# Rescheduled closing trips of a software-pipelined Perceiver layer: the order of the last groups' tiles, PE filler counts and the VectorE step table

A Trainium2 kernel in raw Bass, reviewed for correctness before it was run.

## The reference

~~~python
import numpy as np
import jax
import jax.numpy as jnp
def _softmax(x, axis=-1):
    return jax.nn.softmax(x, axis=axis)
def _gelu(x):
    return jax.nn.gelu(x, approximate=True)
def _silu(x):
    return jax.nn.silu(x)
def _sigmoid(x):
    return jax.nn.sigmoid(x)
def _layernorm(x, axis=-1, eps=1e-05):
    m = jnp.mean(x, axis=axis, keepdims=True)
    v = jnp.var(x, axis=axis, keepdims=True)
    return (x - m) / jnp.sqrt(v + eps)
def _scatter_add(tgt, idx, src, axis=0):
    return tgt.at[idx].add(src)
def _segment_sum(src, seg, n):
    return jax.ops.segment_sum(src, seg, n)
kernel_name = 'mk_perceiver_d1_seqx_r4_394631'
def setup_inputs(seed: int=0):
    np.random.seed(seed)
    _w = jnp.asarray
    def _rec_inputs():
        import jax
        import jax.numpy as jnp
        _rk = jax.random.key(seed)
        x = -0.000125 + 0.9999 * jax.random.normal(jax.random.fold_in(_rk, 1), (128, 32, 256), jnp.float32)
        _lenS = 32 - jax.random.randint(jax.random.fold_in(_rk, 7), (128,), 0, max(1, 32 // 4) + 1, jnp.int32)
        _lenS2 = 257 - jax.random.randint(jax.random.fold_in(_rk, 8), (128,), 0, max(1, 257 // 4) + 1, jnp.int32)
        _ctx_768P = jax.random.normal(jax.random.fold_in(_rk, 11), (128, 16, 192), jnp.float32)
        _ctx_768c = jax.random.dirichlet(jax.random.fold_in(_rk, 511), 0.3 * jnp.ones((16,), jnp.float32), (128, 257))
        _ctx_768t = jnp.einsum('bsk,bkd->bsd', _ctx_768c, _ctx_768P)
        _ctx_768t = _ctx_768t * jax.lax.rsqrt(jnp.mean(jnp.square(_ctx_768t)) + 1e-12) * 0.953939
        ctx_768 = 0.00272024 + 0.999456 * (_ctx_768t + 0.3 * jax.random.normal(jax.random.fold_in(_rk, 611), (128, 257, 192), jnp.float32))
        return (x, ctx_768)
    x, ctx_768 = _rec_inputs()
    def _L0_xattn_setup():
        import jax, jax.numpy as jnp
        import numpy as np
        QUERY_DIM = 256
        CONTEXT_DIM = 192
        HEADS = 8
        DIM_HEAD = 64
        INNER = HEADS * DIM_HEAD
        key = jax.random.key(seed)
        ks = jax.random.split(key, 7)
        B, S, L = (8, 1024, 77)
        x = jax.random.normal(ks[0], (B, S, QUERY_DIM), dtype=jnp.float32)
        context = jax.random.normal(ks[1], (B, L, CONTEXT_DIM), dtype=jnp.float32)
        Wq = jax.random.normal(ks[2], (QUERY_DIM, INNER), dtype=jnp.float32) * QUERY_DIM ** (-0.5)
        Wk = jax.random.normal(ks[3], (CONTEXT_DIM, INNER), dtype=jnp.float32) * CONTEXT_DIM ** (-0.5)
        Wv = jax.random.normal(ks[4], (CONTEXT_DIM, INNER), dtype=jnp.float32) * CONTEXT_DIM ** (-0.5)
        Wo = jax.random.normal(ks[5], (INNER, QUERY_DIM), dtype=jnp.float32) * INNER ** (-0.5)
        bo = jax.random.normal(ks[6], (QUERY_DIM,), dtype=jnp.float32) * 0.01
        return {'x': x, 'context': context, 'Wq': Wq, 'Wk': Wk, 'Wv': Wv, 'Wo': Wo, 'bo': bo}
    _L0_xattn_all = _L0_xattn_setup()
    _L0_xattn_in = {k: v for k, v in _L0_xattn_all.items() if k in ('Wq', 'Wk', 'Wv', 'Wo', 'bo')}
    del _L0_xattn_all
    def _L0_attn_setup():
        import jax, jax.numpy as jnp
        import numpy as np
        D = 256
        HS = 64
        H = D // HS
        B, T = (4, 512)
        EPS = 1e-05
        def _reference_tuple_inner(x, ln_g, ln_b, Wx, Ww, bw, Wk, Wv, Wr, Wo):
            Bb, Tt, C = x.shape
            nh, hs = (C // HS, HS)
            mu = x.mean(-1, keepdims=True)
            var = x.var(-1, keepdims=True)
            xn = (x - mu) / jnp.sqrt(var + EPS) * ln_g + ln_b
            w = jax.nn.sigmoid(xn @ Wx @ Ww + bw).reshape(Bb, Tt, nh, hs)
            k = (xn @ Wk).reshape(Bb, Tt, nh, hs)
            v = (xn @ Wv).reshape(Bb, Tt, nh, hs)
            r = jax.nn.sigmoid(xn @ Wr).reshape(Bb, Tt, nh, hs)
            def step(state, inp):
                kt, vt, wt, rt = inp
                state = (1.0 - wt)[..., None] * state + kt[..., None] * vt[..., None, :]
                out = jnp.einsum('bhd,bhde->bhe', rt, state)
                return (state, out)
            init = jnp.zeros((Bb, nh, hs, hs), x.dtype)
            tm = lambda a: jnp.moveaxis(a, 1, 0)
            state, outs = jax.lax.scan(step, init, (tm(k), tm(v), tm(w), tm(r)))
            y = jnp.moveaxis(outs, 0, 1).reshape(Bb, Tt, C) @ Wo
            return (y, state)
        key = jax.random.key(seed)
        ks = jax.random.split(key, 8)
        s = 1.0 / np.sqrt(D)
        mk = lambda k: jax.random.normal(k, (D, D), jnp.float32) * s
        return {'x': jax.random.normal(ks[0], (B, T, D), jnp.float32), 'ln_g': jnp.ones((D,), jnp.float32), 'ln_b': jnp.zeros((D,), jnp.float32), 'Wx': mk(ks[1]), 'Ww': mk(ks[2]), 'bw': jnp.zeros((D,), jnp.float32), 'Wk': mk(ks[3]), 'Wv': mk(ks[4]), 'Wr': mk(ks[5]), 'Wo': mk(ks[6])}
    _L0_attn_all = _L0_attn_setup()
    _L0_attn_in = {k: v for k, v in _L0_attn_all.items() if k in ('ln_g', 'ln_b', 'Wx', 'Ww', 'bw', 'Wk', 'Wv', 'Wr', 'Wo')}
    del _L0_attn_all
    def _L0_ffn_setup():
        import jax, jax.numpy as jnp
        import numpy as np
        D_MODEL, D_FF, RANK = (256, 1024, 64)
        B, S = (4, 1024)
        key = jax.random.key(seed)
        ks = jax.random.split(key, 7)
        return {'x': jax.random.normal(ks[0], (B, S, D_MODEL), dtype=jnp.float32), 'U1': jax.random.normal(ks[1], (D_MODEL, RANK), dtype=jnp.float32) * 0.02, 'V1': jax.random.normal(ks[2], (RANK, D_FF), dtype=jnp.float32) * 0.02, 'b1': jnp.zeros((D_FF,), dtype=jnp.float32), 'U2': jax.random.normal(ks[3], (D_FF, RANK), dtype=jnp.float32) * 0.02, 'V2': jax.random.normal(ks[4], (RANK, D_MODEL), dtype=jnp.float32) * 0.02, 'b2': jnp.zeros((D_MODEL,), dtype=jnp.float32)}
    _L0_ffn_all = _L0_ffn_setup()
    _L0_ffn_in = {k: v for k, v in _L0_ffn_all.items() if k in ('U1', 'V1', 'b1', 'U2', 'V2', 'b2')}
    del _L0_ffn_all
    return {'x': x, 'ctx_768': ctx_768, 'L0_xattn_Wq': _L0_xattn_in['Wq'], 'L0_xattn_Wk': _L0_xattn_in['Wk'], 'L0_xattn_Wv': _L0_xattn_in['Wv'], 'L0_xattn_Wo': _L0_xattn_in['Wo'], 'L0_xattn_bo': _L0_xattn_in['bo'], 'L0_attn_ln_g': _L0_attn_in['ln_g'], 'L0_attn_ln_b': _L0_attn_in['ln_b'], 'L0_attn_Wx': _L0_attn_in['Wx'], 'L0_attn_Ww': _L0_attn_in['Ww'], 'L0_attn_bw': _L0_attn_in['bw'], 'L0_attn_Wk': _L0_attn_in['Wk'], 'L0_attn_Wv': _L0_attn_in['Wv'], 'L0_attn_Wr': _L0_attn_in['Wr'], 'L0_attn_Wo': _L0_attn_in['Wo'], 'L0_ffn_U1': _L0_ffn_in['U1'], 'L0_ffn_V1': _L0_ffn_in['V1'], 'L0_ffn_b1': _L0_ffn_in['b1'], 'L0_ffn_U2': _L0_ffn_in['U2'], 'L0_ffn_V2': _L0_ffn_in['V2'], 'L0_ffn_b2': _L0_ffn_in['b2']}
def reference(x, ctx_768, L0_xattn_Wq, L0_xattn_Wk, L0_xattn_Wv, L0_xattn_Wo, L0_xattn_bo, L0_attn_ln_g, L0_attn_ln_b, L0_attn_Wx, L0_attn_Ww, L0_attn_bw, L0_attn_Wk, L0_attn_Wv, L0_attn_Wr, L0_attn_Wo, L0_ffn_U1, L0_ffn_V1, L0_ffn_b1, L0_ffn_U2, L0_ffn_V2, L0_ffn_b2):
    import jax
    import jax.numpy as jnp
    def _L0_xattn_ref(x, context, Wq, Wk, Wv, Wo, bo):
        import jax, jax.numpy as jnp
        import numpy as np
        QUERY_DIM = 256
        CONTEXT_DIM = 192
        HEADS = 8
        DIM_HEAD = 64
        INNER = HEADS * DIM_HEAD
        B, S, _ = x.shape
        L = context.shape[1]
        scale = DIM_HEAD ** (-0.5)
        q = (x @ Wq).reshape(B, S, HEADS, DIM_HEAD).transpose(0, 2, 1, 3)
        k = (context @ Wk).reshape(B, L, HEADS, DIM_HEAD).transpose(0, 2, 1, 3)
        v = (context @ Wv).reshape(B, L, HEADS, DIM_HEAD).transpose(0, 2, 1, 3)
        attn = jnp.einsum('bhsd,bhld->bhsl', q, k) * scale
        attn = jax.nn.softmax(attn, axis=-1)
        out = jnp.einsum('bhsl,bhld->bhsd', attn, v)
        out = out.transpose(0, 2, 1, 3).reshape(B, S, INNER)
        return out @ Wo + bo
    def _L0_attn_ref(x, ln_g, ln_b, Wx, Ww, bw, Wk, Wv, Wr, Wo):
        import jax, jax.numpy as jnp
        import numpy as np
        D = 256
        HS = 64
        H = D // HS
        B, T = (4, 512)
        EPS = 1e-05
        def _reference_tuple_inner(x, ln_g, ln_b, Wx, Ww, bw, Wk, Wv, Wr, Wo):
            Bb, Tt, C = x.shape
            nh, hs = (C // HS, HS)
            mu = x.mean(-1, keepdims=True)
            var = x.var(-1, keepdims=True)
            xn = (x - mu) / jnp.sqrt(var + EPS) * ln_g + ln_b
            w = jax.nn.sigmoid(xn @ Wx @ Ww + bw).reshape(Bb, Tt, nh, hs)
            k = (xn @ Wk).reshape(Bb, Tt, nh, hs)
            v = (xn @ Wv).reshape(Bb, Tt, nh, hs)
            r = jax.nn.sigmoid(xn @ Wr).reshape(Bb, Tt, nh, hs)
            def step(state, inp):
                kt, vt, wt, rt = inp
                state = (1.0 - wt)[..., None] * state + kt[..., None] * vt[..., None, :]
                out = jnp.einsum('bhd,bhde->bhe', rt, state)
                return (state, out)
            init = jnp.zeros((Bb, nh, hs, hs), x.dtype)
            tm = lambda a: jnp.moveaxis(a, 1, 0)
            state, outs = jax.lax.scan(step, init, (tm(k), tm(v), tm(w), tm(r)))
            y = jnp.moveaxis(outs, 0, 1).reshape(Bb, Tt, C) @ Wo
            return (y, state)
        return _reference_tuple_inner(x, ln_g, ln_b, Wx, Ww, bw, Wk, Wv, Wr, Wo)[0]
    def _L0_ffn_ref(x, U1, V1, b1, U2, V2, b2):
        import jax, jax.numpy as jnp
        import numpy as np
        D_MODEL, D_FF, RANK = (256, 1024, 64)
        B, S = (4, 1024)
        P = jnp.einsum('bsd,dr->bsr', x, U1)
        H = jax.nn.gelu(jnp.einsum('bsr,rf->bsf', P, V1) + b1)
        Q = jnp.einsum('bsf,fr->bsr', H, U2)
        return jnp.einsum('bsr,rd->bsd', Q, V2) + b2
    x = x + _L0_xattn_ref(_layernorm(x, axis=-1), ctx_768, L0_xattn_Wq, L0_xattn_Wk, L0_xattn_Wv, L0_xattn_Wo, L0_xattn_bo)
    x = x + _L0_attn_ref(_layernorm(x, axis=-1), L0_attn_ln_g, L0_attn_ln_b, L0_attn_Wx, L0_attn_Ww, L0_attn_bw, L0_attn_Wk, L0_attn_Wv, L0_attn_Wr, L0_attn_Wo)
    x = x + _L0_ffn_ref(_layernorm(x, axis=-1), L0_ffn_U1, L0_ffn_V1, L0_ffn_b1, L0_ffn_U2, L0_ffn_V2, L0_ffn_b2)
    return x
_drawn_inputs = setup_inputs
def setup_inputs(seed=0):
    import zlib
    import numpy as np
    out = dict(_drawn_inputs(seed))
    spreads = {'L0_attn_ln_g': (1.0, 0.2),
     'L0_attn_ln_b': (0.0, 0.1),
     'L0_attn_bw': (0.0, 0.1),
     'L0_ffn_b1': (0.0, 0.8),
     'L0_ffn_b2': (0.0, 1.48)}
    factors = {'L0_xattn_bo': 3.958,
     'L0_ffn_U1': 8.0,
     'L0_ffn_V1': 8.0,
     'L0_ffn_U2': 8.0,
     'L0_ffn_V2': 8.0}
    for name, (base, spread) in spreads.items():
        noise = np.random.default_rng([zlib.crc32(name.encode()), seed]).standard_normal(out[name].shape)
        drawn = base * np.exp(spread * noise) if base else spread * noise
        out[name] = jnp.asarray(drawn.astype(out[name].dtype))
    for name, factor in factors.items():
        out[name] = (out[name] * factor).astype(out[name].dtype)
    return out
~~~

## The kernel before

This version passed the check below.

Parts that the change does not touch are left out, as marked.

~~~python
from contextlib import ExitStack
import concourse.bass as bass
import concourse.mybir as mybir
import numpy as np
F32 = mybir.dt.float32
F32R = mybir.dt.float32r
U8 = mybir.dt.uint8
ACT = mybir.ActivationFunctionType
ALU = mybir.AluOpType
AX = mybir.AxisListType
B, S, D = 128, 32, 256
L, C = 257, 192
H, DH = 8, 64
INNER = H * DH
F, R = 1024, 64
G = 8
NG = B // G
T = G * S
P = 128
LP = L + 1
LT = 2
SCALE = DH ** -0.5
EPS = 1e-5
A_MIN = 2.0 ** -25
BLK = 8
NB = S // BLK
RING = 3
BANKS = 4
PREP, HERE, POST, FFN, END = 1, 0, -1, -2, -3
FILL1 = [["Sq", "Qf", "WV"], ["O2"], [], ["Qa0"], ["Qa1"], ["Qb"], [], ["Sp", "H0", "H2"]]
FILL2 = [[], ["Y3", "Y1", "XT"], ["Y2", "XT2", "q0", "q2"], ["z", "q1", "q3", "XT3"], ["k"], ["r"], ["Pf", "v"],
         ["TP"]]
NEXT, OLD, OLDER = NG - 1, NG - 2, NG - 3
ENDING = {(NG, 0): [("Sq", OLD), ("WV", NEXT), ("Qf", OLDER)], (NG, 1): [("O2", OLD), ("Y3", OLDER), ("Y1", NEXT)],
          (NG, 2): [("Y2", OLD), ("XT2", NEXT)], (NG, 3): [("z", NEXT)], (NG, 4): [("k", NEXT), ("XT3", OLD)],
          (NG, 5): [("r", NEXT), ("Pf", OLD)], (NG, 6): [("v", NEXT), ("H0", OLD)],
          (NG, 7): [("H2", OLD), ("Qf", OLD), ("Sp", NEXT)],
          (NG + 1, 0): [("Sq", NEXT), ("Y3", OLD), ("O2", NEXT)], (NG + 1, 2): [("Y2", NEXT)],
          (NG + 1, 3): [("XT3", NEXT)], (NG + 1, 4): [("Pf", NEXT)], (NG + 1, 5): [("H0", NEXT)],
          (NG + 1, 7): [("H2", NEXT), ("Qf", NEXT), ("Y3", NEXT)]}
BEGINNING = {1: ["XT"], 2: ["q0", "q2", "q1", "q3"], 3: ["Qa0"], 5: ["Qa1"], 6: ["Qb"]}
BUSY = {("Y2", OLD): 4, ("XT2", NEXT): 5, ("H2", OLD): 2, ("Y3", OLD): 1, ("O2", NEXT): 3, ("Y2", NEXT): 9,
        ("XT3", NEXT): 1, ("Pf", NEXT): 1, ("H2", NEXT): 3, ("Qf", NEXT): 1}
TILES = {"WV": ["WV0", "WV1"]}
for pair in ("H0 H1", "H2 H3"):
    TILES[pair.split()[0]] = pair.split()
TILES.update({n: [n + "e", n + "o"] for n in ("Qa0", "Qa1", "Qb")})
TILES.update({"Sp": ["S0", "S1"], "Sq": ["S2", "S3"]})
SHIFT = {"XT": PREP, "TP": HERE}
SHIFT.update({f"q{p}": PREP for p in range(4)})
SHIFT.update({n: PREP for n in ("Qa0", "Qa1", "Qb")})
SHIFT.update({n: POST for n in "WV Y1 XT2 z k r v Sp".split()})
SHIFT.update({n: FFN for n in "Sq O2 Y2 XT3 Pf H0 H2".split()})
SHIFT.update({n: END for n in ("Qf", "Y3")})
FIRST, LAST = -1, NG + 1
def fills(i, b):
    parts = []
    if i >= NG:
        return [ENDING.get((i, b), []), []]
    if i == FIRST:
        return [[(n, 0) for n in BEGINNING.get(b, [])], []]
    for table in (FILL1, FILL2):
        part = [(n, i + SHIFT[n]) for n in table[b] if 0 <= i + SHIFT[n] < NG]
        parts.append(part)
    if i == 0 and b == 2:
        parts[0].append(("VT", 0))
    if i == 0 and b == 4:
        parts[1].append(("WZ", 0))
    return parts
def bank_table():
    table = {}
    for i in range(FIRST, LAST + 1):
        for b in range(G):
            for part in fills(i, b):
                for name, g in part:
                    for n in TILES.get(name, [name]):
                        k = len(table)
                        table[n, g] = (k % BANKS, k // BANKS + 1)
    return table
BANK = bank_table()
HATS = 7
DECAYS = 5
class Chain:
    def __init__(self, engine, sem):
        self.engine, self.sem, self.k = engine, sem, 0
    def sign(self, instruction):
        instruction.then_inc(self.sem, 1)
        self.k += 1
        return self.k
    def need(self, k):
        self.engine.wait_ge(self.sem, k)
    def link(self, instruction):
        self.need(self.sign(instruction))
def build(nc, a, out):
    with ExitStack() as ctx:
        def sb(name, shape, dt=F32):
            return ctx.enter_context(nc.sbuf_tensor(name, shape, dt))
        def ps(name, shape):
            return ctx.enter_context(nc.psum_tensor(name, shape, F32))
        def sem(name):
            return ctx.enter_context(nc.semaphore(name))
        wq_h, wq_l = (sb(n, [P, 2, INNER], F32R) for n in ("wq_h", "wq_l"))
        wk = sb("wk", [P, 4, C])
        wv_w = sb("wv", [P, 2, H, DH])
        wo_h, wo_l = (sb(n, [P, 4, D], F32R) for n in ("wo_h", "wo_l"))
        w2_h, w2_l = (sb(n, [P, 3, 2, D], F32R) for n in ("w2_h", "w2_l"))
        wz_h, wz_l = (sb(n, [P, 2, D], F32R) for n in ("wz_h", "wz_l"))
        wo2_h, wo2_l = (sb(n, [P, 2, D], F32R) for n in ("wo2_h", "wo2_l"))
        u1, u2 = sb("u1", [P, 2, 2 * R]), sb("u2", [P, 8, R])
        v1, v2 = sb("v1", [P, F]), sb("v2", [P, D])
        bo, b2 = sb("bo", [P, D]), sb("b2", [P, D])
        vecs = sb("vecs", [P, 14])
        ident = sb("ident", [P, P])
        mask = sb("mask", [P, P], U8)
        head = sb("head", [P, 2, 2, H])
        same = sb("same", [P, G])
        diag = sb("diag", [P, S])
        raw_t = [sb(f"raw_t{i}", [P, 2, LP]) for i in range(RING)]
        raw_n = [sb(f"raw_n{i}", [P, LT, C]) for i in range(RING)]
        probs = [sb(f"probs{i}", [P, 2, LP]) for i in range(2)]
        pt = sb("pt", [P, LT, 256])
        nmax, rsum, rinv = sb("nmax", [P, 2]), sb("rsum", [P, 2]), sb("rinv", [P, 2])
        qk = [sb(f"qk{i}", [P, G, 256 + P]) for i in range(2)]
        pc = sb("pc", [P, H + H // 2, T])
        ptm = [sb(f"ptm{i}", [P, 2, 2, G, H]) for i in range(2)]
        psp = sb("psp", [P, G, S])
        vsp = sb("vsp", [P, INNER])
        xin, xn0 = sb("xin", [P, 2, D]), sb("xn0", [P, 2, D])
        xt1_h, xt1_l = (sb(n, [P, 2, T], F32R) for n in ("xt1_h", "xt1_l"))
        qs = sb("qs", [P, 4, T])
        stats, mv = sb("stats", [P, 3, 2, 6]), sb("mv", [P, 3, 2, 2])
        ve, rstd, half = sb("ve", [P, 3, 2]), sb("rstd", [P, 3, 2]), sb("half", [P, 2])
        warm = sb("warm", [P, 2])
        o_h, o_l = (sb(n, [P, 4, T], F32R) for n in ("o_h", "o_l"))
        xb = sb("xb", [P, 2, D])
        x12 = [sb(f"x12_{i}", [P, 2, D]) for i in range(2)]
        xn1, xt2 = sb("xn1", [P, 2, D]), sb("xt2", [P, 2, T])
        xt2_h, xt2_l = (sb(n, [P, 2, T], F32R) for n in ("xt2_h", "xt2_l"))
        at, kt, rt_, vt = (sb(n, [P, 2, T]) for n in ("at", "kt", "rt", "vt"))
        su, inv = sb("su", [P, 2 * T]), sb("inv", [P, 2 * T])
        tot, itot, pr = sb("tot", [P, T // 2]), sb("itot", [P, T // 4]), sb("pr", [P, T // 4, 4])
        wb, cf = sb("wb", [P, T // 16, NB]), sb("cf", [P, T // 16, 9])
        ke, rhat = sb("ke", [P, 2 * T]), sb("rhat", [P, 2 * T])
        khat = sb("khat", [P, NB * (2 * T + BLK)])
        s2 = sb("s2", [P, 8, P])
        o2_h, o2_l = (sb(n, [P, 2, T], F32R) for n in ("o2_h", "o2_l"))
        xn2, xt3 = sb("xn2", [P, 2, D]), sb("xt3", [P, 2, T])
        pf, qf = sb("pf", [P, T]), sb("qf", [P, T])
        hid = sb("hid", [P, 8, T])
        ob = sb("ob", [P, 2, D])
        wxt_raw, ww_raw, tail_t = hid[:, 0:2], hid[:, 2:4], hid[:, 4].rearrange("p (c b) -> p c b", c=2)
        vt_all = hid[:, 5:7].rearrange("p c t -> p (c t)")
        raw_w = qk[1][:].rearrange("p b s -> p (b s)")
        w2_raw, wo_raw, wo2_raw = raw_w[:, 0:1536], raw_w[:, 1536:2560], raw_w[:, 2560:3072]
        wq_raw = khat[:, 0:1024]
        mask_raw, bw_raw = hid[:, 7, 0:P], hid[:, 7, P:P + 2]
        scores = ps("scores", [P, 2, 512])
        ptp = ps("ptp", [P, LT, 256])
# ... lines 159 to 170 left out
        s = {n: sem(n) for n in names}
        x_v = a["x"].rearrange("(g t p) d -> g p t d", g=NG, p=P)
        out_v = out.rearrange("(g t p) d -> g p t d", g=NG, p=P)
        ctxt_v, ctxn_v = a["ctx_t"], a["ctx_n"]
        scratch = nc.dram_tensor("tail_values", [B, INNER], F32, kind="Internal").ap()
        SMALL = [(mask_raw, a["mask"]), (bw_raw, a["bw"]), (head[:], a["head"]), (same[:], a["same"]),
                 (diag[:], a["diag"]), (vecs[:, 0:2], a["ln_g"]), (vecs[:, 2:4], a["ln_b"]),
                 (vecs[:, 6:14], a["b1"])]
        WEIGHTS = [(wv_w[:], a["wv"]), (tail_t, a["ctx_tail"]), (bo[:], a["bo"]), (wo_raw, a["wo"].rearrange("p c d -> p (c d)")),
# ... lines 180 to 182 left out
        W_S, W_B = 16 * len(SMALL), 16 * len(WEIGHTS)
        block = ctx.enter_context(nc.Block())
        @block.sync
        def _(sp):
# ... lines 187 to 198 left out
            def load_xb(g):
                if g > 0:
                    bank, k = BANK["Y1", g - 1]
                    sp.wait_ge(bank_drained[bank], k)
                sp.dma_start(xb[:], x_v[g]).then_inc(xb_in, 16)
            def load_tail_values(g):
                if g == 0:
                    sp.wait_ge(s["zeros_ready"], 1)
                    sp.wait_ge(vt_out, 16)
                else:
                    bank, k = BANK["WV1", g - 1]
                    sp.wait_ge(bank_filled[bank], k)
# ... lines 211 to 215 left out
            def store(g):
                bank, k = BANK["Y3", g]
                sp.wait_ge(bank_drained[bank], k)
                sp.dma_start(out_v[g], ob[:]).then_inc(out_done, 16)
# ... lines 220 to 230 left out
            for i in range(0, LAST + 2):
                for b in range(G):
                    n = i * G + b
                    if b == 2 and 0 <= i - 3 < NG:
                        store(i - 3)
                    if b == 2 and i < NG:
                        load_xb(i)
                    if b == 5 and i < NG:
                        load_tail_values(i)
                    if b == 0 and 3 <= i + 2 < NG:
                        load_x(i + 2)
                    if n + RING < B:
                        load_t(n + RING)
                        load_n(n + RING)
            sp.wait_ge(out_done, 16 * NG)
        @block.tensor
        def _(pe):
# ... lines 248 to 264 left out
            def turn(name, g):
                x_, ready = {"XT": (xn0, "xn0_ready"), "XT2": (xn1, "xn1_ready"), "XT3": (xn2, "xn2_ready")}[name]
                out_ = tile(name, g)
                pe.wait_ge(s[ready], g + 1)
# ... lines 269 to 382 left out
            def y1(g):
                out_ = tile("Y1", g)
                drained("WV1", g)
                if g == 0:
                    pe.wait_ge(s["weights_ready"], 1)
                for t in range(2):
                    t_ = slice(t * P, (t + 1) * P)
                    last = terms(out_[:, t], [((o_h[:, p, t_], o_l[:, p, t_]), (wo_h[:, p], wo_l[:, p]))
                                              for p in range(4)])
                done("Y1", g, last)
            def project(name, g):
                w_h, w_l = {"z": (wz_h, wz_l), "k": (w2_h[:, 0], w2_l[:, 0]), "r": (w2_h[:, 2], w2_l[:, 2])}[name]
# ... lines 395 to 427 left out
            def o2_(g):
                out_ = tile("O2", g)
                drained("S3", g)
                drained("v", g)
                for j in range(8):
                    t, h = j // 4, j % 4
                    r0 = 64 * (h % 2)
                    last = mm(out_[r0:r0 + 64, h // 2, t * P:(t + 1) * P], vt[:, t, h * 64:(h + 1) * 64], s2[:, j],
                              start=True, stop=True)
                done("O2", g, last)
            def y2(g):
                out_ = tile("Y2", g)
                drained("O2", g)
                for t in range(2):
                    t_ = slice(t * P, (t + 1) * P)
                    last = terms(out_[:, t], [((o2_h[:, c, t_], o2_l[:, c, t_]), (wo2_h[:, c], wo2_l[:, c]))
                                              for c in range(2)])
                done("Y2", g, last)
            def pf_(g):
                out_ = tile("Pf", g)
                drained("XT3", g)
                for c in range(2):
                    last = mm(out_[:, 0], u1[:, c], xt3[:, c], start=c == 0, stop=c == 1)
                done("Pf", g, last)
            def hidden(i, g):
                even, odd = tile(f"H{i}", g), tile(f"H{i + 1}", g)
                drained("Pf", g)
                for c in range(2):
                    f = (2 * i + 2 * c) * P
# ... lines 457 to 460 left out
            def qf_(g):
                out_ = tile("Qf", g)
                drained("H3", g)
                for c in range(8):
                    r0 = 64 * (c % 2)
                    last = mm(out_[r0:r0 + 64, 0], u2[:, c], hid[:, c], start=c < 2, stop=c > 5)
                done("Qf", g, last)
            def y3(g):
                out_ = tile("Y3", g)
                drained("Qf", g)
                for t in range(2):
                    last = mm(out_[:, t], qf[:, t * P:(t + 1) * P], v2[:], start=True, stop=True)
                done("Y3", g, last)
            steps = {"WV": wv, "Y1": y1, "v": v, "O2": o2_, "Y2": y2, "Pf": pf_, "Qf": qf_, "Y3": y3,
                     "TP": turn_tails, "VT": lambda g: tail_values(), "WZ": lambda g: wz_product()}
            for n in ("XT", "XT2", "XT3"):
                steps[n] = lambda g, n=n: turn(n, g)
            for n in "zkr":
                steps[n] = lambda g, n=n: project(n, g)
            for i in range(4):
                steps[f"q{i}"] = lambda g, i=i: q(i, g)
            steps["Sp"], steps["Sq"] = lambda g: s_tiles(0, g), lambda g: s_tiles(1, g)
            for j in range(2):
                steps[f"Qa{j}"] = lambda g, j=j: qk_wide(j, g)
# ... lines 485 to 492 left out
            for i in range(FIRST, LAST + 1):
                for b in range(G):
# ... lines 495 to 500 left out
                    for name, g in before:
                        steps[name](g)
                        if (name, g) in BUSY:
                            stay_busy(BUSY[name, g])
                    if 0 <= n < B:
                        pv(n)
# ... lines 507 to 509 left out
        def _(act):
# ... lines 511 to 533 left out
            def step(name, g):
                if name in ("Y1", "Y2", "Y3", "TP") or name[0] == "S":
                    return
                for n in TILES.get(name, [name]):
                    t = wait_tile(n, g)
                    if n == "XT":
                        go(xt1_h[:], t[:], ACT.Copy).then_inc(s["xt1_h_ready"], 1)
                    elif n == "XT2":
                        for c in range(2):
                            last = go(xt2[:, c], t[:, c], ACT.Identity, scale=vecs[:, c:c + 1],
                                      bias=vecs[:, 2 + c:3 + c])
                        drain(n, g, last)
                        bank, k = BANK["XT2", g]
                        act.wait_ge(bank_drained[bank], k)
                        go(xt2_h[:], xt2[:], ACT.Copy).then_inc(s["xt2_h_ready"], 1)
                    elif n == "XT3":
                        drain(n, g, go(xt3[:], t[:], ACT.Copy))
                    elif n[0] == "q":
                        drain(n, g, go(qs[:, int(n[1])], t[:, 0], ACT.Copy, scale=SCALE))
                    elif n[:2] in ("Qa", "Qb"):
                        of_batch = "p k (b s) -> p k b s"
                        if n[1] == "a":
                            h = 2 * int(n[2]) + (n[3] == "o")
                            to = qk[g % 2][:, :, 0:256].rearrange("p b (k h s) -> p k h b s", k=2, s=S)[:, :, h]
                        else:
                            to = qk[g % 2][:, :, 256:384].rearrange("p b (j o s) -> p o j b s", o=2, s=S)                                [:, int(n[2] == "o")]
                        drain(n, g, go(to, t[:].rearrange(of_batch, b=G), ACT.Copy))
                    elif n[:2] == "WV":
                        go(o_h[:, 2 * int(n[2]):2 * int(n[2]) + 2], t[:], ACT.Copy).then_inc(s["o_h_ready"], 1)
                    elif n == "VT":
# ... lines 564 to 576 left out
                    elif n == "v":
                        drain(n, g, go(vt[:], t[:], ACT.Copy))
                    elif n == "O2":
                        go(o2_h[:], t[:], ACT.Copy).then_inc(s["o2_h_ready"], 1)
                    elif n == "Pf":
                        drain(n, g, go(pf[:], t[:, 0], ACT.Copy))
                    elif n[0] == "H":
# ... lines 584 to 587 left out
                        drain(n, g, last)
                    elif n == "Qf":
                        drain(n, g, go(qf[:], t[:, 0], ACT.Copy))
            act.dma_start(wq_raw, a["wq"].rearrange("p c d -> p (c d)")).then_inc(wq_in, 16)
# ... lines 592 to 620 left out
        def _(dve):
# ... lines 622 to 634 left out
            def norm_stats(x, ln):
# ... lines 636 to 640 left out
                link(last)
                v_.tensor_scalar(ve[:, ln], mv[:, ln, :, 1], EPS * EPS / (1.0 + EPS) if ln == 1 else EPS, None,
                                 ALU.add).then_inc(s[f"var{ln}_ready"], 1)
            def norm_apply(x, ln, g, xn_):
# ... lines 645 to 658 left out
                                 rinv[:].rearrange("p (r o) -> p r o", o=1).to_broadcast([P, 2, L]),
                                 ALU.mult).then_inc(s["probs_ready"], 1)
            a4, su4, inv4 = (x.rearrange("p (n j) -> p n j", j=4)
                             for x in (at[:].rearrange("p c t -> p (c t)"), su[:], inv[:]))
            tot1 = tot[:].rearrange("p (n o) -> p n o", o=1)
            halves = tot[:].rearrange("p (m h) -> p m h", h=2)
            firsts = tot[:].rearrange("p (n q h) -> p n q h", q=NB, h=2)[:, :, :, 0]
            def decay(g, k, instruction):
                instruction.then_inc(s["dec_ready"], 1)
            def decayed(g, k):
                dve.wait_ge(s["dec_ready"], DECAYS * g + k)
            by_half = "p (m h j) -> p m h j"
            def step(n, g):
                if n == "ln0":
                    dve.wait_ge(x_in, 16 * (g + 1))
                    norm_stats(xin, 0)
                elif n == "xn0":
                    if g > 0:
                        bank, k = BANK["XT", g - 1]
                        dve.wait_ge(bank_filled[bank], k)
                    norm_apply(xin, 0, g, xn0)
                elif n == "xn1":
                    norm_apply(x12[g % 2], 1, g, xn1)
                elif n == "xn2":
                    norm_apply(x12[g % 2], 2, g, xn2)
                elif n == "XT":
                    t = wait_tile(n, g)
                    dve.wait_ge(s["xt1_h_ready"], g + 1)
                    drain(n, g, v_.tensor_tensor(xt1_l[:], t[:], xt1_h[:].bitcast(F32), ALU.subtract))
                elif n == "XT2":
                    dve.wait_ge(s["xt2_h_ready"], g + 1)
                    v_.tensor_tensor(xt2_l[:], xt2[:], xt2_h[:].bitcast(F32), ALU.subtract)\
                        .then_inc(s["xt2_l_ready"], 1)
                elif n[:2] == "WV":
                    j = int(n[2])
                    t = wait_tile(n, g)
                    dve.wait_ge(s["o_h_ready"], 2 * g + j + 1)
                    j_ = slice(2 * j, 2 * j + 2)
                    drain(n, g, v_.tensor_tensor(o_l[:, j_], t[:], o_h[:, j_].bitcast(F32), ALU.subtract))
                elif n == "O2":
                    t = wait_tile(n, g)
                    dve.wait_ge(s["o2_h_ready"], g + 1)
                    drain(n, g, v_.tensor_tensor(o2_l[:], t[:], o2_h[:].bitcast(F32), ALU.subtract))
                elif n == "WZ":
                    t = wait_tile(n, g)
                    dve.wait_ge(s["wz_h_ready"], 1)
                    drain(n, g, v_.tensor_tensor(wz_l[:], t[:], wz_h[:].bitcast(F32), ALU.subtract))
                elif n == "psp":
                    t = wait_tile("TP", g)
                    drain("TP", g, v_.tensor_tensor(
                        psp[:], t[:, 0:1, 0:S].to_broadcast([P, G, S]),
                        same[:].rearrange("p (b o) -> p b o", o=1).to_broadcast([P, G, S]), ALU.mult))
                elif n == "Y1":
                    dve.wait_ge(s["xb_ready"], g + 1)
                    t = wait_tile(n, g)
                    drain(n, g, v_.tensor_tensor(x12[g % 2][:], t[:], xb[:], ALU.add))
                    drained("Y1", g)
                    norm_stats(x12[g % 2], 1)
                elif n == "Y2":
                    t = wait_tile(n, g)
                    drain(n, g, v_.tensor_tensor(x12[g % 2][:], t[:], x12[g % 2][:], ALU.add))
                    drained("Y2", g)
                    norm_stats(x12[g % 2], 2)
                elif n == "Y3":
                    dve.wait_ge(s["ob_ready"], g + 1)
                    t = wait_tile(n, g)
                    drain(n, g, v_.tensor_tensor(ob[:], t[:], ob[:], ALU.add))
                elif n[0] == "S":
                    t = wait_tile(n, g)
                    c, e = int(n[1]) // 2, int(n[1]) % 2
                    drain(n, g, v_.copy_predicated(s2[:, 2 * c + e:2 * c + e + 5:4],
                                                   mask[:].rearrange("p (o q) -> p o q", o=1).to_broadcast([P, 2, P]),
                                                   t[:, 0].rearrange("p (t q) -> p t q", t=2)))
                elif n == "su":
                    drained("z", g)
                    link(v_.tensor_scalar(su4[:, :, 2:3], a4[:, :, 3:4], A_MIN, None, ALU.max))
                    link(v_.scalar_tensor_tensor(su4[:, :, 1:2], a4[:, :, 2:3], A_MIN, su4[:, :, 2:3], ALU.max,
                                                 ALU.mult))
                    decay(g, 1, v_.scalar_tensor_tensor(su4[:, :, 0:1], a4[:, :, 1:2], A_MIN, su4[:, :, 1:2],
                                                        ALU.max, ALU.mult))
                    decayed(g, 1)
                    decay(g, 2, v_.scalar_tensor_tensor(tot1, a4[:, :, 0:1], A_MIN, su4[:, :, 0:1], ALU.max,
                                                        ALU.mult))
                elif n[0] == "i":
                    j = int(n[1])
                    marks[n] = sign(v_.reciprocal(inv4[:, :, j:j + 1], su4[:, :, j:j + 1]))
                elif n == "ti":
                    decayed(g, 2)
                    decay(g, 3, v_.reciprocal(itot[:].rearrange("p (m o) -> p m o", o=1), halves[:, :, 1:2]))
                elif n == "pr":
                    need(marks["i2"])
                    decay(g, 5, v_.tensor_tensor(pr[:], inv[:].rearrange("p (m h j) -> p m h j", h=2, j=4)[:, :, 1],
                                                 halves[:, :, 1:2].to_broadcast([P, T // 4, 4]), ALU.mult))
                elif n == "rh":
                    drained("r", g)
                    decayed(g, 5)
                    for h, factor in enumerate((inv[:].rearrange(by_half, h=2, j=4)[:, :, 0], pr[:])):
                        v_.scalar_tensor_tensor(rhat[:].rearrange(by_half, h=2, j=4)[:, :, h],
                                                rt_[:].rearrange("p c t -> p (c t)").rearrange(by_half, h=2, j=4)
                                                [:, :, h], 1.0, factor, ALU.add, ALU.mult)\
                            .then_inc(s["rhat_ready"], 1)
                elif n == "cf":
                    v_.tensor_copy(cf[:, :, 0:9:4], firsts[:, :, 1:NB])
                    link(v_.tensor_tensor(wb[:].rearrange("p n (q o) -> p (n q) o", o=1), halves[:, :, 0:1],
                                          halves[:, :, 1:2], ALU.mult))
                    link(v_.tensor_tensor(cf[:, :, 3:8:4], wb[:, :, 1:3], firsts[:, :, 2:4], ALU.mult))
                    decay(g, 4, v_.tensor_tensor(cf[:, :, 6:7], wb[:, :, 1:2], cf[:, :, 7:8], ALU.mult))
            GAPS = [[["psp-1"], [], ["S2-2", "S3-2", "WV0-1", "WV1-1"]],
                    [[], [], ["O2-2", "Y3-3", "Y1-1"]],
                    [["XT+1", "xn1-1"], [], []],
                    [["Y2-2"], ["XT2-1", "xn2-2"], []],
                    [[], ["su-1"], ["ti-1", "i0-1"]],
                    [[], ["cf-1"], ["i1-1"]],
                    [["i2-1", "pr-1"], [], ["rh-1", "ln0+2"]],
                    [[], ["S0-1", "S1-1"], ["xn0+2"]]]
            def gap(i, b, k):
                for item in GAPS[b][k]:
                    n, g = item[:-2], i + int(item[-2:])
                    if 0 <= g < NG:
                        step(n, g)
            v_.memset(half[:], -0.5).then_inc(s["half_ready"], 1)
            step("ln0", 0)
            step("xn0", 0)
            def split(raw, hi, lo, then=None):
                link(v_.tensor_copy(hi, raw))
                last = v_.tensor_tensor(lo, raw, hi.bitcast(F32), ALU.subtract)
                if then is not None:
                    last.then_inc(then, 1)
            def constants():
                dve.wait_ge(s["wq_ready"], 1)
                v_.memset(vsp[:], 0.0).then_inc(s["zeros_ready"], 1)
                v_.memset(s2[:], 0.0)
                v_.memset(su[:], 1.0)
                v_.memset(inv[:], 1.0)
                v_.memset(khat[:], 0.0)
                dve.wait_ge(small_in, W_S)
                v_.tensor_copy(mask[:], mask_raw)
                v_.tensor_scalar(vecs[:, 4:6], bw_raw, 0.5, None, ALU.mult)
                v_.tensor_scalar(vecs[:, 0:2], vecs[:, 0:2], (1.0 + EPS) ** -0.5, None, ALU.mult)\
                    .then_inc(s["small_ready"], 1)
                dve.wait_ge(s["small_ready"], 1)
            whole, of_three = "p c d -> p (c d)", "p w c d -> p (w c d)"
            w2_parts = [x[:].rearrange(of_three) for x in (w2_h, w2_l)]
            dve.wait_ge(wq_in, 16)
            split(wq_raw, wq_h[:].rearrange(whole), wq_l[:].rearrange(whole), s["wq_ready"])
            for i in range(FIRST, LAST + 2):
                for b in range(G):
                    n = i * G + b
                    gap(i, b, 0)
                    if 0 <= n + 1 < B:
                        nmaxs(n + 1)
                    gap(i, b, 1)
                    if 0 <= n + 1 < B:
                        norm_probs(n + 1)
                    gap(i, b, 2)
                    if (i, b) == (FIRST, 3):
                        constants()
                    if (i, b) == (0, 0):
                        dve.wait_ge(wb_in, W_B)
                        split(w2_raw[:, 0:1024], *(x[:, 0:1024] for x in w2_parts))
                    if (i, b) == (0, 1):
                        split(wo_raw, wo_h[:].rearrange(whole), wo_l[:].rearrange(whole))
                    if (i, b) == (0, 2):
                        split(w2_raw[:, 1024:1536], *(x[:, 1024:1536] for x in w2_parts))
                        link(v_.tensor_scalar(wo2_raw, wo2_raw, 0.5, None, ALU.mult))
                        split(wo2_raw, wo2_h[:].rearrange(whole), wo2_l[:].rearrange(whole), s["weights_ready"])
                    if (i, b) == (0, 5):
                        step("WZ", 0)
        @block.gpsimd
        def _(pool):
            p_ = nc.gpsimd
            def drained(name, g):
                bank, k = BANK[name, g]
                pool.wait_ge(bank_drained[bank], k)
            def tail_column(n):
                g, b = n // G, n % G
                pool.wait_ge(s["probs_ready"], n + 1)
                if b == 0 and g > 1:
                    bank, k = BANK["TP", g - 2]
                    pool.wait_ge(bank_filled[bank], k)
                p_.tensor_tensor(ptm[g % 2][:, :, :, b],
                                 probs[n % 2][:, :, L - 1:L].rearrange("p r (o u) -> p r o u", o=1)
                                 .to_broadcast([P, 2, 2, H]), head[:], ALU.mult).then_inc(s["ptm_ready"], 1)
            def hat(n, g):
                done, decays = HATS * g, DECAYS * g
                own = khat[:].rearrange("p (q s) -> p q s", q=NB)[:, :, 0:2 * T]\
                    .rearrange("p q (n i) -> p q n i", i=S)
                of_block = "p (n q h j) -> p q n h j"
                k_, su_ = (x.rearrange(of_block, q=NB, h=2, j=4)
                           for x in (kt[:].rearrange("p c t -> p (c t)"), su[:]))
                by_half = "p (m h j) -> p m h j"
                if n == "k0":
                    drained("k", g)
                    pool.wait_ge(s["dec_ready"], decays + 1)
                    i = p_.tensor_tensor(own[:, :, :, 0:4], k_[:, :, :, 0], su_[:, :, :, 0], ALU.mult)
                elif n == "k1":
                    i = p_.tensor_tensor(ke[:].rearrange(by_half, h=2, j=4)[:, :, 1],
                                         kt[:].rearrange("p c t -> p (c t)").rearrange(by_half, h=2, j=4)[:, :, 1],
                                         su[:].rearrange(by_half, h=2, j=4)[:, :, 1], ALU.mult)
                elif n == "k2":
                    pool.wait_ge(s["dec_ready"], decays + 3)
                    pool.wait_ge(s["hat_ready"], done + 2)
                    i = p_.tensor_tensor(own[:, :, :, 4:8], ke[:].rearrange(of_block, q=NB, h=2, j=4)[:, :, :, 1],
                                         itot[:].rearrange("p (n q o) -> p q n o", q=NB, o=1)
                                         .to_broadcast([P, NB, T // 16, 4]), ALU.mult)
                elif n == "k3":
                    pool.wait_ge(s["hat_ready"], done + 1)
                    i = p_.tensor_tensor(ke[:].rearrange(of_block, q=NB, h=2, j=4)[:, :, :, 0], own[:, :, :, 0:4],
                                         tot[:].rearrange("p (n q h) -> p q n h", q=NB, h=2)[:, :, :, 1:2]
                                         .to_broadcast([P, NB, T // 16, 4]), ALU.mult)
                elif n[0] == "x":
                    q = int(n[1])
                    pool.wait_ge(s["dec_ready"], decays + 4)
                    pool.wait_ge(s["hat_ready"], done + 4)
                    n_blocks = "p (n i) -> p n i"
                    i = p_.tensor_tensor(
                        khat[:, q * 2 * T:(q + 1) * 2 * T].rearrange(n_blocks, i=S)[:, :, 0:q * BLK]
                        .rearrange("p n (b e) -> p n b e", e=BLK),
                        ke[:].rearrange(n_blocks, i=S)[:, :, 0:q * BLK].rearrange("p n (b e) -> p n b e", e=BLK),
                        cf[:, :, 3 * q - 3:4 * q - 3].rearrange("p n (b o) -> p n b o", o=1)
                        .to_broadcast([P, T // 16, q, BLK]), ALU.mult)
                i.then_inc(s["hat_ready"], 1)
            def rows(x):
                return x[:].rearrange("p (o d) -> p o d", o=1).to_broadcast([P, 2, D])
            def residual(g):
                if g == 0:
                    pool.wait_ge(wb_in, W_B)
                pool.wait_ge(xb_in, 16 * (g + 1))
                p_.tensor_tensor(xb[:], xb[:], rows(bo), ALU.add).then_inc(s["xb_ready"], 1)
            def residual2(g):
                drained("Y2", g)
                if g > 0:
                    pool.wait_ge(out_done, 16 * g)
# ... lines 892 to 895 left out
            STEPS = [[[], []], [[], ["ln1-1"]], [[], []], [["ln2-2"], []], [[], ["xb+0"]],
                     [["k0-1", "k1-1"], ["k2-1", "k3-1", "x1-1", "x2-1", "x3-1"]], [[], []],
                     [["ln0+2"], ["ob-2"]]]
            def part(i, b, k):
                for item in STEPS[b][k]:
                    name, g = item[:-2], i + int(item[-2:])
                    if 0 <= g < NG:
                        if name[:2] == "ln":
                            rstds(int(name[2]), g)
                        elif name == "xb":
                            residual(g)
                        elif name == "ob":
                            residual2(g)
                        else:
                            hat(name, g)
            pool.wait_ge(s["half_ready"], 1)
# ... lines 912 to 926 left out
def kernel(x, ctx_768, L0_xattn_Wq, L0_xattn_Wk, L0_xattn_Wv, L0_xattn_Wo, L0_xattn_bo, L0_attn_ln_g,
# ... lines 928 to 969 left out
    a = {n: nc.dram_tensor(f"in_{n}", v.shape, mybir.dt.from_np(v.dtype), kind="ExternalInput").ap()
         for n, v in arrays.items()}
    out = nc.dram_tensor("out", (B * S, D), F32, kind="ExternalOutput").ap()
# ... lines 973 to 976 left out
~~~

## The change

The last two trips have no new batches to overlap with, so their critical path ends in the chain from O2 through Y2, XT3, Pf, H and Qf to Y3. The change moves the non-urgent `Qf` and `Y3` of the older groups later, behind urgent tiles such as `Y1`, `O2` and `Y2`. It gives VectorE a separate step table, `AT_END`, for trips `i >= NG`, in which `Y3` is drained in block 3 instead of ahead of `Y1`. The `stay_busy` counts are refitted so that TensorE stays occupied in the new gaps.

~~~diff
--- before.py
+++ after.py
@@ -30,18 +30,18 @@
 FILL1 = [["Sq", "Qf", "WV"], ["O2"], [], ["Qa0"], ["Qa1"], ["Qb"], [], ["Sp", "H0", "H2"]]
 FILL2 = [[], ["Y3", "Y1", "XT"], ["Y2", "XT2", "q0", "q2"], ["z", "q1", "q3", "XT3"], ["k"], ["r"], ["Pf", "v"],
          ["TP"]]
 NEXT, OLD, OLDER = NG - 1, NG - 2, NG - 3
-ENDING = {(NG, 0): [("Sq", OLD), ("WV", NEXT), ("Qf", OLDER)], (NG, 1): [("O2", OLD), ("Y3", OLDER), ("Y1", NEXT)],
-          (NG, 2): [("Y2", OLD), ("XT2", NEXT)], (NG, 3): [("z", NEXT)], (NG, 4): [("k", NEXT), ("XT3", OLD)],
-          (NG, 5): [("r", NEXT), ("Pf", OLD)], (NG, 6): [("v", NEXT), ("H0", OLD)],
-          (NG, 7): [("H2", OLD), ("Qf", OLD), ("Sp", NEXT)],
-          (NG + 1, 0): [("Sq", NEXT), ("Y3", OLD), ("O2", NEXT)], (NG + 1, 2): [("Y2", NEXT)],
-          (NG + 1, 3): [("XT3", NEXT)], (NG + 1, 4): [("Pf", NEXT)], (NG + 1, 5): [("H0", NEXT)],
-          (NG + 1, 7): [("H2", NEXT), ("Qf", NEXT), ("Y3", NEXT)]}
+ENDING = {(NG, 0): [("Sq", OLD), ("WV", NEXT)], (NG, 1): [("O2", OLD), ("Y1", NEXT)],
+          (NG, 2): [("Y2", OLD), ("Qf", OLDER), ("XT2", NEXT)], (NG, 3): [("Y3", OLDER), ("z", NEXT)],
+          (NG, 4): [("k", NEXT), ("XT3", OLD)], (NG, 5): [("r", NEXT), ("Pf", OLD)],
+          (NG, 6): [("v", NEXT), ("H0", OLD)], (NG, 7): [("H2", OLD), ("Sp", NEXT)],
+          (NG + 1, 0): [("Sq", NEXT), ("O2", NEXT)], (NG + 1, 1): [("Qf", OLD), ("Y2", NEXT)],
+          (NG + 1, 2): [("Y3", OLD)], (NG + 1, 3): [("XT3", NEXT)], (NG + 1, 4): [("Pf", NEXT)],
+          (NG + 1, 5): [("H0", NEXT)], (NG + 1, 7): [("H2", NEXT), ("Qf", NEXT), ("Y3", NEXT)]}
 BEGINNING = {1: ["XT"], 2: ["q0", "q2", "q1", "q3"], 3: ["Qa0"], 5: ["Qa1"], 6: ["Qb"]}
-BUSY = {("Y2", OLD): 4, ("XT2", NEXT): 5, ("H2", OLD): 2, ("Y3", OLD): 1, ("O2", NEXT): 3, ("Y2", NEXT): 9,
-        ("XT3", NEXT): 1, ("Pf", NEXT): 1, ("H2", NEXT): 3, ("Qf", NEXT): 1}
+BUSY = {("Qf", OLDER): 5, ("Y3", OLDER): 8, ("H2", OLD): 2, ("O2", NEXT): 1, ("Y3", OLD): 15,
+        ("XT3", NEXT): 4, ("Pf", NEXT): 2, ("H2", NEXT): 9, ("Qf", NEXT): 2}
 TILES = {"WV": ["WV0", "WV1"]}
 for pair in ("H0 H1", "H2 H3"):
     TILES[pair.split()[0]] = pair.split()
 TILES.update({n: [n + "e", n + "o"] for n in ("Qa0", "Qa1", "Qb")})
@@ -770,10 +770,13 @@
                     [[], ["su-1"], ["ti-1", "i0-1"]],
                     [[], ["cf-1"], ["i1-1"]],
                     [["i2-1", "pr-1"], [], ["rh-1", "ln0+2"]],
                     [[], ["S0-1", "S1-1"], ["xn0+2"]]]
+            AT_END = [list(x) for x in GAPS]
+            AT_END[1] = [[], [], ["O2-2", "Y1-1"]]
+            AT_END[3] = GAPS[3][:2] + [["Y3-3"]]
             def gap(i, b, k):
-                for item in GAPS[b][k]:
+                for item in (AT_END if i >= NG else GAPS)[b][k]:
                     n, g = item[:-2], i + int(item[-2:])
                     if 0 <= g < NG:
                         step(n, g)
             v_.memset(half[:], -0.5).then_inc(s["half_ready"], 1)
~~~

## The check

The check is the build for the chip, then a run in the instruction-level simulator with its race detector on. The run must end, and the outputs must be finite and agree with the reference within bounds. The ways it can end:

A. it passes
B. a data race: two accesses to the same memory (SBUF, PSUM or DRAM) that nothing orders, a PSUM bank conflict among them
C. a semaphore race: a wait that different increments can meet, or an increment or clear that is not ordered with a wait and can change what the wait sees
D. deadlock or hang: instructions wait on each other for ever, whether the build finds the cycle, the simulator stops, or the run times out
E. NaN or inf turns up in an output or on the way
F. wrong values: finite, but they differ from the reference by more than the check allows
G. a read of memory that was never written or still holds another tile's data, or an access out of bounds
H. the build refuses the kernel: no space, an operand or instruction that the hardware rules do not allow, or a check of the builder such as low-precision accumulation
I. the chip stops the program with an error

## The review, before the run

With NG = 16, OLDER, OLD and NEXT are groups 13, 14 and 15. Only trips 16 to 18 change.

**Completeness.** Old and new `ENDING` hold the same tiles, once each. VectorE drains Y3 13 at (16,3), Y3 14 at (17,3) and Y3 15 at (18,3). Its loop runs to `LAST + 1` = 18, so none is lost.

**Banks.** `bank_table` is rebuilt from the same lists, so tile j reuses the bank of tile j-4. Counting from (16,0), the order is S2, S3, WV0, WV1, O2 14, Y1 15, Y2 14, Qf 13, XT2 15, Y3 13, z, k, XT3 14, r.
- Y3 13 follows Y1 15 in its bank, and r follows Y3 13. VectorE drains Y3 13 before it reaches `su`, so neither stalls for ever.
- In trip 17, H1 15 follows Y3 14, which VectorE drains in block 3 after xn2 15. That needs only Y2 15 and the Pool's `ln2`.
- No cycle appears.

**Output path.** `ob` for 14 waits for `out_done` at 16*14, which needs store 13 and hence Y3 13, drained at (16,3). `ob` for 15 waits for store 14, which needs Y3 14, drained at (17,3). Both are reachable, and `ob_ready` counts match.

**Single buffers.**
- `hid`: Qf 13 precedes H0 14, and Qf 14 precedes H0 15, on both TensorE and ScalarE.
- `qf`: Y3 13 precedes Qf 14 on TensorE, and ScalarE waits for the Qf 14 tile before overwriting.
- `o2_h`, `o2_l`, `xn2`, `vt` and `s2` keep their old order of reader before next writer.

**`stay_busy`.** The first filler still comes in block (16,2), after the last `pv`. The body is not shown, but later positions add no earlier access.

**x12, the place that deserves the least trust.** It has two copies, indexed by `g % 2`, so groups 13 and 15 share `x12[1]`. VectorE overwrites it in the Y1 step for 15: `v_.tensor_tensor(x12[g % 2][:], t[:], xb[:], ALU.add)`. GpSimd's `residual2(13)` waits for Y2 13 and builds `ob`, evidently from `x12[1]`. It runs as `ob-2` in block (15,7).

In the regular table the entry is `["O2-2", "Y3-3", "Y1-1"]`. Y3 for g-2 executes `dve.wait_ge(s["ob_ready"], g + 1)` just before Y1 for g. That wait was the only thing proving that GpSimd had finished reading the old `x12` copy. In the old ending, Y3 13 waited for `ob_ready` 14 and Y1 15 came next.

`AT_END[1]` is `["O2-2", "Y1-1"]`, and the Y3 13 wait moves to block 3, after the overwrite. The remaining waits do not replace it:
- `xb_ready` 16 comes from `residual(15)` in Pool block (15,4), before `ob` 13.
- Hats 14 are Pool block (15,5), also earlier.
- The last `tail_column`, 127, sits between the two parts of (15,6) if the hidden loop has the expected shape, hence before `ob` 13.
- The Pool's next work is `ln1` for 15, which waits for statistics computed after Y1 15.
- The Y1 tile wait reaches TensorE, ScalarE and earlier Pool work, but never `ob` 13.

So a GpSimd read and a VectorE write of `x12[1]` have no path between them. The Trainium skill's "Trainium Architecture — The Big Picture" says engines run in parallel and synchronize only through semaphores. In practice GpSimd probably finishes microseconds earlier, so values would likely be right, but a detector that follows semaphore order should report it.

**Numerics.** No arithmetic changes.

The main doubts are the hidden Pool loop and whether the detector needs overlap in time.

Chances: A 19%, B 73%, C 1%, D 4%, E 0.5%, F 1%, G 0.5%, H 0.5%, I 0.5%.

Forecast: B

## The result

The version failed with a data race.

~~~text
RaceCondition: Single-core race (core 0)
WRITE(x12_1) without proper synchronization with prior op READ(x12_1) which is Pool instruction #313, but this WRITE is only synchronized with Pool instructions through #312.
Prior Instruction I-13275 :  PL TensorTensor wait:S[out_done]>=208 out=[dt.float32@ob_set:[[512, 128], [1, 512]]] in=[dt.float32@x12_1_set:[[512, 128], [1, 512]], dt.float32@b2_set:[[256, 128], [0, 2], [1, 256]]] op=AluOpType.add  update:S[ob_ready]++1
Current Instruction I-12483 : DVE TensorTensor wait:S[bank_filled3]>=129 out=[dt.float32@x12_1_set:[[512, 128], [1, 512]]] in=[dt.float32@gb3_set:[[512, 128], [1, 512]], dt.float32@xb_set:[[512, 128], [1, 512]]] op=AluOpType.add  update:S[bank_drained3]++1
~~~

## The repair

A later version passed the same check. Against the failing version:

~~~diff
--- before.py
+++ after.py
@@ -704,18 +704,20 @@
                     dve.wait_ge(s["wz_h_ready"], 1)
                     drain(n, g, v_.tensor_tensor(wz_l[:], t[:], wz_h[:].bitcast(F32), ALU.subtract))
                 elif n == "psp":
                     t = wait_tile("TP", g)
                     drain("TP", g, v_.tensor_tensor(
                         psp[:], t[:, 0:1, 0:S].to_broadcast([P, G, S]),
                         same[:].rearrange("p (b o) -> p b o", o=1).to_broadcast([P, G, S]), ALU.mult))
                 elif n == "Y1":
                     dve.wait_ge(s["xb_ready"], g + 1)
+                    if g > 1:
+                        dve.wait_ge(s["ob_ready"], g - 1)
                     t = wait_tile(n, g)
                     drain(n, g, v_.tensor_tensor(x12[g % 2][:], t[:], xb[:], ALU.add))
                     drained("Y1", g)
                     norm_stats(x12[g % 2], 1)
                 elif n == "Y2":
                     t = wait_tile(n, g)
                     drain(n, g, v_.tensor_tensor(x12[g % 2][:], t[:], x12[g % 2][:], ALU.add))
                     drained("Y2", g)
                     norm_stats(x12[g % 2], 2)
~~~

## Why

`x12` has two copies chosen by `g % 2`, so groups 13 and 15 share `x12[1]`. VectorE writes it in the Y1 step with `v_.tensor_tensor(x12[g % 2][:], t[:], xb[:], ALU.add)`. GpSimd reads it to build `ob`.

**The two instructions in the message.** The prior one waits for `S[out_done]>=208`. In `residual2` that wait is `16 * g`, so g is 13. It reads `x12_1`, writes `ob` and increments `ob_ready`.

The current one reads bank 3 and `xb` and waits for `bank_filled3` at 129. In the new order the table has 34 tiles for each of 16 groups plus VT and WZ, 546 in all, of which 36 stand in `ENDING`. The endings therefore begin at index 510. Before Y1 15 stand S2, S3, WV0, WV1 and O2 14, so Y1 15 has index 515. That is bank 515 % 4 = 3, fill 515 // 4 + 1 = 129. The writer is Y1 of group 15, in trip 16, block 1.

**What used to order them.** The regular table has `["O2-2", "Y3-3", "Y1-1"]`. In trip 16 this is Y3 13 and then Y1 15. The Y3 step begins with `dve.wait_ge(s["ob_ready"], g + 1)`, there 14, and the fourteenth increment is made by the very GpSimd read of group 13. VectorE executed that wait just before the overwrite. The wait was written to protect `ob`, and it also protected `x12`.

`AT_END[1] = [[], [], ["O2-2", "Y1-1"]]` takes Y3 13 out of that gap, and `AT_END[3]` puts it two blocks later. Y1 15 keeps its waits on `xb_ready` and on its tile. `residual(15)` is in Pool block (15,4), before `ob-2` in (15,7), so `xb_ready` says nothing about `ob` 13. The checker's words agree: the write is ordered with Pool instructions through #312, and the read is #313.

Only this pair is exposed. Y1 14 runs in trip 15 under the regular table, and no Y1 follows group 15.

**The repair.** The added lines are `if g > 1:` and `dve.wait_ge(s["ob_ready"], g - 1)`. For g = 15 the wait is for 14, the increment signed by the reading instruction. It therefore puts the write after the end of the read: a cure, not a way to quiet the check. `residual2(13)` needs Y2 13 and the stores through group 12, neither of which depends on Y1 15, so no cycle arises. Under the regular table the wait repeats the one of Y3 for g - 2 just ahead of it. The repair has no other line.

**The rest of the change.** `BUSY` has no part in the fault. Taking back only `AT_END` would not be a repair. VectorE would then have Y3 13 before Y1 15 and `xn1` 15. TensorE has XT2 15, which waits for `xn1_ready`, before Y3 13. VectorE would wait for TensorE's Y3 13, and TensorE for VectorE's `xn1` (not run).

The evidence does not settle which instruction #312 is, since the Pool loop is left out, nor whether any value would have come out wrong.

## On a chip

It could do harm: if GpSimd ran late enough, `ob` of group 13 could be built partly from group 15's `x12`, which is a wrong output with no error. The skill page on the architecture says the engines run in parallel and are ordered only by semaphores; that GpSimd usually finishes first is likely from the block order (15,7) against (16,1), but no timing was shown.

## The review in hindsight

The review forecast B and named the exact pair: GpSimd's read of `x12[1]` for group 13 and VectorE's Y1 write for group 15. The deciding step was asking what else a moved wait had protected: "That wait was the only thing proving that GpSimd had finished reading the old `x12` copy." It then closed the substitutes one at a time, `xb_ready`, the hats, the last `tail_column`, `ln1` and the Y1 tile wait, by their place in Pool order. The message bears this out: ordering reaches #312 and stops one instruction short.

Its stated doubt about the left-out Pool loop was fair. `ob-2` follows `xb+0` in `STEPS` either way, but a `tail_column` 127 placed after `ob-2` could have given a path through TP 15 to VectorE, so that part of the argument did depend on the loop; the message shows that no such path reached the read. One small slip of notation: it quotes the Y3 wait with `g + 1` while using g for the Y1 group; in those terms the value is g - 1.

## What to carry to other kernels

When a step that contains a semaphore wait is moved later, list everything behind it in the old program order that relied on that wait, including buffers the step itself never touches. For each rotating buffer, find the last reader on each other engine and an increment that covers it, and check that the next writer is ordered after that count, by its own wait or by an earlier one that still stands ahead of it. A wait placed at the overwrite moves with it in a later reordering; one inherited from a neighbouring step may not.
